# A change to a kernel

A Trainium2 kernel in raw Bass. Each change is traced through the code before it is run; then its result is given, and at the end why.

## The inputs

From the reference program:

~~~python
kernel_name = 'mk_xattn_ffn_d1_seqx_r4_bff9a6'
~~~

The reference program's inputs, by name, type and shape:

~~~text
x: float32 [8, 112, 256]
ctx_1024: float32 [8, 375, 256]
mask_Bx1xSxS2_ff0: float32 [8, 1, 112, 375]
L0_xattn_wo_w: float32 [256, 256]
L0_xattn_wo_b: float32 [256]
L0_ffn_gw: float32 [256, 32]
L0_ffn_gb: float32 [32]
L0_ffn_w1: float32 [32, 256, 128]
L0_ffn_b1: float32 [32, 128]
L0_ffn_w3: float32 [32, 256, 128]
L0_ffn_b3: float32 [32, 128]
L0_ffn_w2: float32 [32, 128, 256]
L0_ffn_b2: float32 [32, 256]
L0_ffn_sw1: float32 [256, 256]
L0_ffn_sb1: float32 [256]
L0_ffn_sw3: float32 [256, 256]
L0_ffn_sb3: float32 [256]
L0_ffn_sw2: float32 [256, 256]
L0_ffn_sb2: float32 [256]
~~~

## The kernel

This version passes the check below. Parts that the changes do not touch are left out, as marked.

~~~python
from contextlib import ExitStack
import concourse.bass as bass
from concourse import mybir
ALU = mybir.AluOpType
ACT = mybir.ActivationFunctionType
AX = mybir.AxisListType
F32 = mybir.dt.float32
F32R = mybir.dt.float32r
U32 = mybir.dt.uint32
I32 = mybir.dt.int32
P = 128
BANK = 512
HEADS = 16
TOPK = 4
KEEP_GROUPS = 4
GROUPS = 8
EPS = 1e-5
BIG = 3.0e38
def xattn_moe_kernel(nc, x, ctx, mask, wo_w, wo_b, gw, gb, w1, b1, w3, b3, w2, b2,
                     sw1, sb1, sw3, sb3, sw2, sb2, out):
    B, S, D = x.shape
    SK = ctx.shape[1]
    SKE = SK + SK % 2
    KT = 3
    KP = SK // KT
    DH = D // HEADS
    DK = D // P
    E, _, INTER = w1.shape
    VC = 32
    NSH = sw1.shape[1] // INTER
    NE = E + NSH
    GE = E // GROUPS
    T = B * S
    NCH = 2
    CB = B // NCH
    CT = CB * S
    assert KP * KT == SK and INTER == P and DK == 2 and DH == 16 and NSH == 2 and CT <= BANK and B % 2 == 0
    HPQ = 4
    QPB = HEADS // HPQ
    NQ = B * QPB
    RING = 2 * HPQ
    WARM = 6
    POOL_HEADS, ACT_HEADS = (0, 1, 2), (3,)
    def ring_units():
        units = [("k0", 0), ("q", 0), ("k1", 0)]
        for p in range(NQ + 1):
            if p:
                units += [("prob", HPQ * (p - 1) + j) for j in range(HPQ)]
            units += closing(p)
        return units + [("ctxT", B - 1)]
    def closing(p):
        b, r = p // QPB, p % QPB
        if p < NQ and r < 3 and b + 1 < B:
            return [(("k0", "k1", "q")[r], b + 1)]
        if p < NQ and r == 3 and b:
            return [("ctxT", b - 1)]
        return []
    UNIT = {u: n for n, u in enumerate(ring_units())}
    PART = P
    NBLK = -(-((TOPK * T + E * (PART - 1)) // PART) * PART // P)
    NWORD = -(-NBLK * P // (4 * PART))
    LIM = -(-T // PART)
    SHARES = (4, 2, 2, 2)
    STEP = 32
    N_ZERO = -(-NBLK // 4)
    DR = D + 8
    TAG = D + TOPK
    xs = nc.dram_tensor("expert_rows", (NBLK * P, DR), F32, kind="Internal").ap()
    ys = nc.dram_tensor("expert_out", (TOPK * T + NBLK * P, D), F32, kind="Internal").ap()
    with ExitStack() as st:
        def sb(name, shape, dt=F32):
            return st.enter_context(nc.sbuf_tensor(name, shape, dt))
        def sem(name):
            return st.enter_context(nc.semaphore(name))
        ps = st.enter_context(nc.psum_tensor("ps", [P, 8, BANK], F32))
        ident = sb("ident", [P, P])
        normed = sb("normed", [S, B, DR])
        x2 = sb("x2", [S, B, D])
        gw_sb = sb("gw_sb", [P, DK, E])
        gb_sb = sb("gb_sb", [S, E])
        b1T = sb("b1T", [P, NE])
        b3T = sb("b3T", [P, NE])
        b2a = sb("b2a", [NE, D])
        stats = sb("stats", [S, B, 6])
        mv = sb("mv", [S, B, 2])
        veps = sb("veps", [S, B])
        std = sb("std", [S, B])
        rstd = sb("rstd", [S, B])
        w13 = sb("w13", [P, DK, E, 2 * INTER])
        w2s = sb("w2s", [P, E, D])
        sw13 = sb("sw13", [P, DK, NSH, 2 * INTER])
        sw2s = sb("sw2s", [P, NSH, D])
        zero = sb("zero", [P, 4 * D])
        xf = sb("xf", [P, DK, T])
        slot_i = sb("slot_i", [P, NBLK], I32)
        slot = sb("slot", [P, NBLK])
        tag_i = sb("tag_i", [S, B], I32)
        empty = sb("empty", [P, NBLK, DR - D])
        x0_in = sem("x0_in")
        x_in = sem("x_in")
        const_in = sem("const_in")
        bias_in = sem("bias_in")
        wo_in = sem("wo_in")
        ctx_in = [sem("ctx_in0"), sem("ctx_in1")]
        mask_in = [sem("mask_in0"), sem("mask_in1")]
        ident_zero = sem("ident_zero")
        ident_ok = sem("ident_ok")
        half_ok = sem("half_ok")
        b2_zero = sem("b2_zero")
        values_zero = sem("values_zero")
        ones_ok = sem("ones_ok")
        bias_T = sem("bias_T")
# ... lines 113 to 115 left out
        dve_step2 = sem("dve_step2")
        q_ok = sem("q_ok")
        values_ok = sem("values_ok")
        ring_full = sem("ring_full")
# ... lines 120 to 131 left out
        var_ok = sem("var_ok")
        std_ok = sem("std_ok")
# ... lines 134 to 144 left out
        S_BANK, T_BANK, SUM_BANK, AUX_BANK = 0, HPQ, HPQ + 2, HPQ + 3
        LOGITS = SUM_BANK
        def route(pe, b):
            for k in range(DK):
                ins = nc.tensor.matmul(ps[0:S, LOGITS, b * E:(b + 1) * E], xf[:, k, b * S:(b + 1) * S],
                                       gw_sb[:, k, :], start=(k == 0), stop=(k == DK - 1))
            return ins
        def attention(block, sba):
            x_sb = sba("x_sb", [S, B, D])
            wo_raw = sba("wo_raw", [P, DK, D])
            woT = sba("woT", [P, DK, D])
            wob = sba("wob", [S, D])
            b1r = sba("b1r", [NE, P])
            b3r = sba("b3r", [NE, P])
            ctx_sb = sba("ctx_sb", [KP, 2, KT, D])
            mask_sb = sba("mask_sb", [S, 2, SK])
            vaug = sba("vaug", [KP, 2, KT, HEADS, VC])
            kT = sba("kT", [P, 2, DK, SK])
            qT = sba("qT", [P, 2, DK, 2, S])
            half = sba("half", [P, 2])
            z = sba("z", [S, RING, SK])
            zmax = sba("zmax", [S, RING])
            pT = sba("pT", [KP, RING, KT * S])
            sums = sba("sums", [P, QPB * S])
            rsum = sba("rsum", [S, HEADS])
            att = sba("att", [S, D])
            attT = sba("attT", [P, DK, S])
            prj = sba("prj", [S, D])
            @block.sync
            def _(sp):
                def load_context(b):
                    sp.dma_start(ctx_sb[:, b % 2], ctx[b].rearrange("(t p) d -> p t d", p=KP)).then_inc(ctx_in[b % 2], 16)
                def load_mask(b):
                    sp.dma_start(mask_sb[:, b % 2], mask[b, 0]).then_inc(mask_in[b % 2], 16)
                sp.dma_start(x_sb[:, 0, :], x[0]).then_inc(x0_in, 16)
                load_context(0)
                load_mask(0)
                sp.dma_start(x_sb[:, 1:B, :], x[1:B].rearrange("b s d -> s b d")).then_inc(x_in, 16)
                load_context(1)
                load_mask(1)
                sp.dma_start(b1r[0:NSH, :], sb1.rearrange("(t p) -> t p", p=P)).then_inc(bias_in, 16)
                sp.dma_start(b1r[NSH:NE, :], b1).then_inc(bias_in, 16)
                sp.dma_start(b3r[0:NSH, :], sb3.rearrange("(t p) -> t p", p=P)).then_inc(bias_in, 16)
                sp.dma_start(b3r[NSH:NE, :], b3).then_inc(bias_in, 16)
                sp.dma_start(wo_raw[:], wo_w.rearrange("(t p) d -> p t d", p=P)).then_inc(wo_in, 16)
                sp.dma_start(wob[:], wo_b.rearrange("(o d) -> o d", o=1).to_broadcast([S, D])).then_inc(const_in, 16)
                sp.dma_start(gw_sb[:], gw.rearrange("(t p) e -> p t e", p=P)).then_inc(const_in, 16)
                sp.dma_start(gb_sb[:], gb.rearrange("(o d) -> o d", o=1).to_broadcast([S, E])).then_inc(const_in, 16)
                sp.wait_ge(b2_zero, 1)
                sp.dma_start(b2a[0:E, :], b2).then_inc(const_in, 16)
                sp.dma_start(b2a[E:E + 1, :], sb2.rearrange("(o d) -> o d", o=1)).then_inc(const_in, 16)
                def load_shared():
                    for which, w in ((0, sw1), (1, sw3)):
                        for k in range(DK):
                            sp.dma_start(sw13[:, k, :, which * INTER:(which + 1) * INTER],
                                         w.rearrange("(k p) (t i) -> k p t i", p=P, i=INTER)[k]).then_inc(shared_in, 16)
                    sp.dma_start(sw2s[:], sw2.rearrange("(t p) d -> p t d", p=P)).then_inc(shared_in, 16)
                def load_weights(n):
                    if n < 2 * DK:
                        which, k = n // DK, n % DK
                        sp.dma_start(w13[:, k, :, which * INTER:(which + 1) * INTER],
                                     (w1, w3)[which].rearrange("e (k p) i -> k p e i", p=P)[k]).then_inc(weights_in, 16)
                    else:
                        half = slice((n - 2 * DK) * E // 2, (n - 2 * DK + 1) * E // 2)
                        sp.dma_start(w2s[:, half, :], w2[half].rearrange("e i d -> i e d")).then_inc(weights_in, 16)
                def clear_rows(n):
                    deep = min(4, NBLK - 4 * n)
                    sp.dma_start(xs[4 * n * P:(4 * n + deep) * P, 0:D].rearrange("(p r) d -> p r d", p=P),
                                 zero[:, 0:deep * D].rearrange("p (r d) -> p r d", d=D)).then_inc(xs_zero, 16)
                load_shared()
                sp.wait_ge(zero_ok, 1)
                sp.wait_ge(empty_ok, 3)
                sp.dma_start(xs.rearrange("(j p) d -> p j d", p=P)[:, :, D:DR], empty[:]).then_inc(xs_zero, 16)
                for b in range(2, B):
                    sp.wait_ge(ring_full, UNIT["k1", b - 2] + 1)
                    sp.wait_ge(values_ok, b - 1)
                    load_context(b)
                    sp.wait_ge(masked, HEADS * (b - 1))
                    load_mask(b)
                    load_weights(b - 2)
                    for n in range(N_ZERO * (b - 2) // (B - 2), N_ZERO * (b - 1) // (B - 2)):
                        clear_rows(n)
            @block.gpsimd
            def _(pool):
                pool.memset(ident[:], 0.0).then_inc(ident_zero, 1)
                pool.wait_ge(ident_zero, 1)
                pool.affine_select(out=ident[:], in_=ident[:], compare_op=ALU.not_equal, fill=1.0, base=0,
                                   pattern=[[-1, P]], channel_multiplier=1).then_inc(ident_ok, 1)
                pool.memset(b2a[:], 0.0).then_inc(b2_zero, 1)
                pool.memset(zero[:], 0.0).then_inc(zero_ok, 1)
                pool.iota(slot_i[:], [[P, NBLK]], base=0, channel_multiplier=1).then_inc(places, 1)
                pool.iota(tag_i[:], [[S, B]], base=0, channel_multiplier=1).then_inc(places, 1)
                pool.memset(normed[:, :, D:DR], 0.0).then_inc(places, 1)
                pool.memset(empty[:], -1.0).then_inc(empty_ok, 1)
                pool.wait_ge(places, 3)
                pool.tensor_copy(slot[:], slot_i[:]).then_inc(places, 1)
                pool.tensor_copy(normed[:, :, TAG], tag_i[:]).then_inc(tags_ok, 1)
                pool.wait_ge(places, 4)
                pool.wait_ge(empty_ok, 1)
                pool.tensor_copy(empty[:, :, 0], slot[:]).then_inc(empty_ok, 1)
                pool.tensor_scalar(empty[:, :, TOPK], slot[:], float(TOPK * T), None, ALU.add).then_inc(empty_ok, 1)
                pool.memset(vaug[:], 0.0).then_inc(values_zero, 1)
                pool.wait_ge(values_zero, 1)
                pool.memset(vaug[:, :, :, :, DH:DH + 1].rearrange("p a t h c -> p (a t h) c"), 1.0).then_inc(ones_ok, 1)
                pool.wait_ge(ones_ok, 1)
                def values(b):
                    pool.wait_ge(ctx_in[b % 2], 16 * (b // 2 + 1))
                    if b >= 2:
                        pool.wait_ge(valued, QPB * (b - 1))
                    pool.tensor_copy(vaug[:, b % 2, :, :, 0:DH],
                                     ctx_sb[:, b % 2].rearrange("p t (h c) -> p t h c", c=DH)).then_inc(values_ok, 1)
                for p in range(NQ):
                    for j in POOL_HEADS:
                        n = HPQ * p + j
                        pool.wait_ge(masked, n + 1)
                        pool.tensor_scalar(z[:, n % RING, :], z[:, n % RING, :], -1.0, zmax[:, n % RING:n % RING + 1],
                                           ALU.mult, ALU.add).then_inc(by_pool, 1)
                    if p == 0:
                        values(0)
                    elif p % QPB == 2 and p // QPB + 1 < B:
                        values(p // QPB + 1)
            @block.tensor
            def _(pe):
                def warm(n, bank=SUM_BANK):
                    for _ in range(n):
                        nc.tensor.matmul(ps[:, bank, :].rearrange("p (r c) -> p r c", c=P), ident[:],
                                         ident[:].unsqueeze(1).to_broadcast([P, BANK // P, P]), start=True, stop=True)
                def bank_of(unit):
                    n = UNIT[unit]
                    if n >= 2:
                        pe.wait_ge(ring_read, n - 1)
                    return ps[:, T_BANK + n % 2, :]
                def turn_keys(b, t):
                    bank = bank_of((f"k{t}", b))
                    if t == 0:
                        pe.wait_ge(ctx_in[b % 2], 16 * (b // 2 + 1))
                    for c in range(KT):
                        ins = nc.tensor.transpose(bank[:, c * KP:(c + 1) * KP], ctx_sb[:, b % 2, c, t * P:(t + 1) * P],
                                                  ident[0:KP, 0:KP])
                    ins.then_inc(ring_full, 1)
                def turn_queries(b):
                    bank = bank_of(("q", b))
                    pe.wait_ge(q_ok, b + 1)
                    for t in range(DK):
                        ins = nc.tensor.transpose(bank[:, t * S:(t + 1) * S], normed[:, b, t * P:(t + 1) * P],
                                                  ident[0:S, 0:S])
                    ins.then_inc(ring_full, 1)
                def turn_att(b):
                    bank = bank_of(("ctxT", b))
                    pe.wait_ge(att_ok, 2 * b + 2)
                    for k in range(DK):
                        ins = nc.tensor.transpose(bank[:, k * S:(k + 1) * S], att[:, k * P:(k + 1) * P], ident[0:S, 0:S])
                    ins.then_inc(ring_full, 1)
# ... lines 298 to 308 left out
                def close(p):
                    for kind, b in closing(p):
                        if kind == "q":
                            turn_queries(b)
                        elif kind == "ctxT":
                            turn_att(b)
                        else:
                            turn_keys(b, int(kind[1]))
                def score(p):
                    b, g = p // QPB, p % QPB
                    if g == 0:
                        pe.wait_ge(ring_read, max(UNIT["q", b], UNIT["k0", b]) + 1)
                    if g == 2:
                        pe.wait_ge(ring_read, UNIT["k1", b] + 1)
                    if p:
                        pe.wait_ge(masked, HPQ * p)
                    for j in range(HPQ):
                        rows = slice(32 * j, 32 * j + 32)
                        nc.tensor.matmul(ps[0:S, S_BANK + j, 0:SK], qT[rows, b % 2, g // 2, g % 2, :],
                                         kT[rows, b % 2, g // 2, :], start=True, stop=True).then_inc(scores, 1)
# ... lines 329 to 349 left out
                    for g in range(QPB):
                        ins = nc.tensor.transpose(ps[0:S, AUX_BANK, g * P:(g + 1) * P], sums[:, g * S:(g + 1) * S], ident[:])
                    ins.then_inc(turned, 1)
                def project(b):
                    pe.wait_ge(ring_read, UNIT["ctxT", b] + 1)
                    pe.wait_ge(att_ok, 2 * b + 2)
                    for k in range(DK):
                        ins = nc.tensor.matmul(ps[0:S, AUX_BANK, 0:D], attT[:, k, :], woT[:, k, :],
                                               start=(k == 0), stop=(k == DK - 1))
                    ins.then_inc(projected, 1)
                pe.wait_ge(ident_ok, 1)
                warm(WARM)
                turn_keys(0, 0)
                warm(1)
                turn_queries(0)
                warm(1)
                turn_keys(0, 1)
                warm(1)
                for p in range(NQ + 2):
                    if p < NQ:
                        score(p)
                    if p < 2:
                        warm(2)
                    if p == 0:
                        pe.wait_ge(bias_in, 16 * 4)
                        nc.tensor.transpose(ps[:, AUX_BANK, 0:NE], b1r[:], ident[0:NE, 0:NE])
                        nc.tensor.transpose(ps[:, AUX_BANK, P:P + NE], b3r[:], ident[0:NE, 0:NE]).then_inc(bias_T, 1)
                    if p == 1:
                        pe.wait_ge(bias_copied, 2)
                        pe.wait_ge(wo_in, 16)
                        for t in range(DK):
                            for k in range(DK):
                                ins = nc.tensor.transpose(ps[:, AUX_BANK, (k * DK + t) * P:(k * DK + t + 1) * P],
                                                          wo_raw[:, t, k * P:(k + 1) * P], ident[:])
                        ins.then_inc(bias_T, 1)
                    if p % QPB == 0 and p >= 2 * QPB:
                        project(p // QPB - 2)
                    if p % QPB == 2 and p > QPB:
                        turn_sums(p // QPB - 1)
                    for j in range(HPQ):
# ... lines 390 to 394 left out
                pe.wait_ge(masked, HPQ * NQ)
                warm(2, S_BANK)
                turn_sums(B - 1)
                warm(2, S_BANK)
                turn_att(B - 1)
                warm(1, S_BANK)
                project(B - 1)
                for c, own_batches in ((0, range(0, B // 2)), (1, range(B // 2, B - 1))):
# ... lines 403 to 410 left out
                    if b in (0, B // 2):
                        pe.wait_ge(xf_by_act, 2 if b == 0 else 4)
                    route(pe, b)
            @block.scalar
            def _(act):
                def copy_keys(b, t):
                    n = UNIT[f"k{t}", b]
                    act.wait_ge(ring_full, n + 1)
                    nc.scalar.copy(kT[:, b % 2, t, :], ps[:, T_BANK + n % 2, 0:SK]).then_inc(ring_read, 1)
                def copy_queries(b):
                    n = UNIT["q", b]
                    act.wait_ge(ring_full, n + 1)
                    if b == 0:
                        act.wait_ge(half_ok, 2)
                    for par in range(2):
                        ins = nc.scalar.activation(qT[:, b % 2, :, par, :],
                                                   ps[:, T_BANK + n % 2, 0:DK * S].rearrange("p (t s) -> p t s", t=DK),
                                                   ACT.Copy, scale=half[:, par:par + 1])
                    ins.then_inc(ring_read, 1)
                def copy_att(b):
                    n = UNIT["ctxT", b]
                    act.wait_ge(ring_full, n + 1)
                    nc.scalar.copy(attT[:].rearrange("p k s -> p (k s)"),
                                   ps[:, T_BANK + n % 2, 0:DK * S]).then_inc(ring_read, 1)
                def copy_sums(b):
                    act.wait_ge(valued, QPB * (b + 1))
                    nc.scalar.copy(sums[:], ps[:, SUM_BANK, 0:QPB * S]).then_inc(sums_ok, 1)
                def weigh(n):
                    at = UNIT["prob", n]
                    act.wait_ge(ring_full, at + 1)
                    nc.scalar.activation(pT[:, n % RING, :], ps[0:KP, T_BANK + at % 2, 0:KT * S],
                                         ACT.Exp).then_inc(ring_read, 1)
                def roots(lo, hi, turn):
                    act.wait_ge(var_ok, turn)
                    nc.scalar.activation(std[:, lo:hi], veps[:, lo:hi], ACT.Sqrt).then_inc(std_ok, 1)
                roots(0, 1, 1)
                def lower(p):
                    for j in ACT_HEADS:
                        n = HPQ * p + j
                        act.wait_ge(masked, n + 1)
                        nc.scalar.activation(z[:, n % RING, :], z[:, n % RING, :], ACT.Identity, scale=-1.0,
                                             bias=zmax[:, n % RING:n % RING + 1]).then_inc(by_act, 1)
                copy_keys(0, 0)
                copy_queries(0)
                copy_keys(0, 1)
                roots(1, B, 2)
                for p in range(NQ + 1):
                    for j in range(HPQ):
                        if p:
                            weigh(HPQ * (p - 1) + j)
                        if j == 1 and p % QPB == 1 and p > QPB:
                            copy_sums(p // QPB - 1)
                    for kind, b in closing(p):
                        if kind == "q":
                            copy_queries(b)
                        elif kind == "ctxT":
                            copy_att(b)
                        else:
                            copy_keys(b, int(kind[1]))
                    if p < NQ:
                        lower(p)
                copy_sums(B - 1)
                roots(0, B - 1, 3)
                copy_att(B - 1)
                for n, (lo, hi, k) in enumerate(((0, B // 2, 0), (0, B // 2, 1), (B // 2, B - 1, 0), (B // 2, B - 1, 1))):
                    act.wait_ge(xT_full, n + 1)
                    nc.scalar.copy(xf[:, k, lo * S:hi * S], ps[:, n, 0:(hi - lo) * S]).then_inc(xf_by_act, 1)
                roots(B - 1, B, 4)
            @block.vector
            def _(dve):
                made = {"n": 0}
                def then_wait(ins):
                    made["n"] += 1
                    ins.then_inc(dve_step, 1)
                    dve.wait_ge(dve_step, made["n"])
                def variances(lo, hi):
                    for b in range(lo, hi):
                        ins = nc.vector.bn_aggr(mv[:, b, :], stats[:, b, :])
                    then_wait(ins)
                    nc.vector.tensor_scalar(veps[:, lo:hi], mv[:, lo:hi, 1], EPS, None, ALU.add).then_inc(var_ok, 1)
                def inverses(lo, hi, turn):
                    dve.wait_ge(std_ok, turn)
                    then_wait(nc.vector.reciprocal(rstd[:, lo:hi], std[:, lo:hi]))
                def normalise(b, src, done):
                    nc.vector.tensor_scalar(normed[:, b, 0:D], src[:, b, :], mv[:, b, 0:1], rstd[:, b:b + 1],
                                            ALU.subtract, ALU.mult).then_inc(done, 1)
                def mask_and_max(p):
                    b = p // QPB
                    if p % QPB == 0:
                        dve.wait_ge(mask_in[b % 2], 16 * (b // 2 + 1))
                    for j in range(HPQ):
                        n = HPQ * p + j
                        dve.wait_ge(scores, n + 1)
                        nc.vector.tensor_tensor_reduce(
                            out=z[:, n % RING, :], in0=ps[0:S, S_BANK + j, 0:SK], in1=mask_sb[:, b % 2, :],
                            scale=-1.0, scalar=BIG, op0=ALU.add, op1=ALU.min,
                            accum_out=zmax[:, n % RING:n % RING + 1]).then_inc(masked, 1)
                def divide(b):
                    dve.wait_ge(turned, b + 1)
                    then_wait(nc.vector.reciprocal(
                        rsum[:], ps[0:S, AUX_BANK, :].rearrange("s (h c) -> s h c", c=VC)[:, :, DH]))
                    for t in range(DK):
                        nc.vector.tensor_tensor(
                            att[:, t * P:(t + 1) * P].rearrange("s (j e c) -> s e j c", e=2, c=DH),
                            ps[0:S, AUX_BANK, 2 * t * P:2 * (t + 1) * P].rearrange("s (e j c) -> s e j c", e=2, c=VC)[:, :, :, 0:DH],
                            rsum[:, 8 * t:8 * t + 8].rearrange("s (e j) -> s e j", e=2).unsqueeze(3).to_broadcast([S, 2, 4, DH]),
                            ALU.mult).then_inc(att_ok, 1)
                def residual(b):
                    if b == 0:
                        dve.wait_ge(const_in, 16 * 5)
                    dve.wait_ge(projected, b + 1)
                    nc.vector.tensor_tensor(prj[:], ps[0:S, AUX_BANK, 0:D], wob[:], ALU.add).then_inc(prj_ok, 1)
                    dve.wait_ge(prj_ok, b + 1)
                    then_wait(nc.vector.scalar_tensor_tensor(x2[:, b, :], prj[:], 0.0, x_sb[:, b, :], ALU.max, ALU.add))
                    then_wait(nc.vector.bn_stats(stats[:, b, :], x2[:, b, :]))
                dve.wait_ge(ident_ok, 1)
                for par in range(2):
                    nc.vector.tensor_reduce(half[:, par:par + 1],
                                            ident[:].rearrange("p (j o c) -> p o j c", o=2, c=DH)[:, par], AX.XY,
                                            ALU.add).then_inc(half_ok, 1)
                dve.wait_ge(x0_in, 16)
                then_wait(nc.vector.bn_stats(stats[:, 0, :], x_sb[:, 0, :]))
                variances(0, 1)
                inverses(0, 1, 1)
                normalise(0, x_sb, q_ok)
                dve.wait_ge(x_in, 16)
                for b in range(1, B):
                    ins = nc.vector.bn_stats(stats[:, b, :], x_sb[:, b, :])
                then_wait(ins)
                variances(1, B)
                for p in range(NQ + 1):
                    if p < NQ:
                        mask_and_max(p)
                    if p == 0:
                        inverses(1, B, 2)
                    if p < B - 1:
                        normalise(p + 1, x_sb, q_ok)
                    if p == 0:
                        dve.wait_ge(bias_T, 1)
                        nc.vector.tensor_copy(b1T[:], ps[:, AUX_BANK, 0:NE]).then_inc(bias_copied, 1)
                        nc.vector.tensor_copy(b3T[:], ps[:, AUX_BANK, P:P + NE]).then_inc(bias_copied, 1)
                    if p == 1:
                        dve.wait_ge(bias_T, 2)
                        nc.vector.tensor_copy(woT[:].rearrange("p k d -> p (k d)"), ps[:, AUX_BANK, :]).then_inc(wo_copied, 1)
                    if p % QPB == 2 and p > QPB:
                        divide(p // QPB - 1)
                    if p % QPB == 0 and p >= 2 * QPB:
                        residual(p // QPB - 2)
                divide(B - 1)
                variances(0, B - 1)
                inverses(0, B - 1, 3)
                for b in range(B - 1):
                    normalise(b, x2, xn_ok)
                residual(B - 1)
                variances(B - 1, B)
                inverses(B - 1, B, 4)
                normalise(B - 1, x2, xn_ok)
        gate_step = dve_step2
        scale_in = sem("scale_in")
        lmax_ok = sem("lmax_ok")
        probs_ok = sem("probs_ok")
        const_ok = sem("const_ok")
        ones_ok2 = sem("ones_ok2")
        h1_full = sem("h1_full")
        h3_full = sem("h3_full")
        silu_ok = sem("silu_ok")
        hs_ok = sem("hs_ok")
        sel_ok = sem("sel_ok")
# ... lines 579 to 611 left out
        def experts(block, sbe):
# ... lines 613 to 653 left out
            pack = sbe("pack", [4 * NWORD, NWORD])
            word_i = sbe("word_i", [1, NWORD], I32)
            places5 = sbe("places5", [P, 4])
            hs = sbe("hs", [P, NSH, T])
# ... lines 658 to 666 left out
            BY_DVE, BY_PE = range(0, B // 2), range(B // 2, B)
# ... lines 668 to 675 left out
            def owner_of(words, n):
                return (words[n // 4] >> (5 * (n % 4))) & (E - 1)
            MARKS_AT, TO_AT = 6, 5
            GATES_AT = 10
            DIAG_AT = GATES_AT + 3 * TOPK + 1
            def next_rows(j):
                if j < TOPK - 2:
                    return range(j + 1, j + 2)
                if j == TOPK - 2:
                    return range(j + 1, j + 3)
                return range(j + 2, min(j + 3, NBLK))
            T_BANKS, U_BANKS, H_BANK, Y_BANKS = (4, 5), (6, 7), 0, (2, 3)
            @block.sync
            def _(sp):
                sp.dma_start(b13[:, :, 0:INTER], b1.rearrange("(o e) i -> o e i", o=1).to_broadcast([P, E, INTER])).then_inc(scale_in, 16)
                sp.dma_start(b13[:, :, INTER:2 * INTER], b3.rearrange("(o e) i -> o e i", o=1).to_broadcast([P, E, INTER])).then_inc(scale_in, 16)
                def load(j):
                    if j >= 4:
                        sp.wait_ge(xg_turned, j - 3)
                    sp.dma_start(xg[:, j % 4, :], xs[P * j:P * (j + 1), 0:D]).then_inc(xg_in[j % 4], 16)
                sp.wait_ge(hs_ok, 2 * NSH)
                for j in range(NBLK):
                    if j < TOPK:
                        sp.wait_ge(scattered[TOPK - 1 - j], 16 * B)
                    load(j)
                    if j == MARKS_AT:
                        sp.dma_start(marks[:], xs.rearrange("(j p) d -> p j d", p=P)[:, :, D:DR]).then_inc(marks_in, 16)
                for r in reversed(range(TOPK)):
                    for q in range(4):
                        sp.wait_ge(y_sent[q], 16 * len(range(q, NBLK - r, 4)))
                    wide = B // SHARES[r]
                    for c in range(SHARES[r]):
                        sp.dma_start(rows[:, r * B + c * wide:r * B + (c + 1) * wide, :],
                                     ys[r * T + c * wide * S:r * T + (c + 1) * wide * S, :].rearrange("(b s) d -> s b d", s=S)
                                     ).then_inc(rows_in[r][c], 16)
                for b in range(B):
                    if b in BY_DVE:
                        sp.wait_ge(summed, (TOPK - 1) * len(BY_DVE) + b + 1)
                    else:
                        sp.wait_ge(moved, b - BY_PE.start + 1)
                    sp.dma_start(out[b], x2[:, b, :]).then_inc(out_sent, 16)
                sp.wait_ge(out_sent, 16 * B)
            @block.gpsimd
            def _(pool):
                pool.memset(restart[:], 1.0).then_inc(const_ok, 1)
                pool.memset(restart_g[:], 1.0).then_inc(const_ok, 1)
                pool.memset(cw[:], 1.0).then_inc(const_ok, 1)
                pool.memset(ones1[:], 1.0).then_inc(ones_ok2, 1)
                pool.wait_ge(const_ok, 3)
                pool.memset(restart[:, :, 0:1], 0.0).then_inc(const_ok, 1)
                pool.memset(restart_g[:, :, 0:1], 0.0).then_inc(const_ok, 1)
                pool.wait_ge(ones_ok2, 1)
                pool.affine_select(out=earlier1[:], in_=ones1[:, 0:S], compare_op=ALU.is_gt, fill=0.0, base=0,
                                   pattern=[[1, S]], channel_multiplier=-1).then_inc(ones_ok2, 1)
                pool.tensor_copy(ones[:], ones1[:]).then_inc(ones_ok2, 1)
                pool.wait_ge(ones_ok2, 3)
                pool.tensor_copy(earlier[:], earlier1[:]).then_inc(ones_ok2, 1)
                pool.wait_ge(slots_ok, 2)
                pool.wait_ge(xs_zero, 16 * (N_ZERO + 1))
                for r in reversed(range(TOPK)):
                    for b in range(B):
                        pool.indirect_dma_start(xs, bass.IndirectOffsetOnAxis(ap=slots[:, b, r:r + 1], axis=0),
                                                normed[:, b, :], None).then_inc(scattered[r], 16)
                pool.wait_ge(to_ok, 1)
                for j in range(NBLK):
                    pool.wait_ge(y_ok, j + 1)
                    pool.indirect_dma_start(ys, bass.IndirectOffsetOnAxis(ap=to[:, j:j + 1], axis=0),
                                            y_sb[:, j % 4, :], None).then_inc(y_sent[j % 4], 16)
            @block.tensor
            def _(pe):
# ... lines 746 to 811 left out
                def turn_h(j):
                    pe.wait_ge(h_ok, j + 1)
                    if j >= 2:
                        pe.wait_ge(hT_ok, j - 1)
                    nc.tensor.transpose(ps[:, H_BANK + j % 2, 0:P], hh[:, j % 2, :], ident[:]).then_inc(h_turned, 1)
# ... lines 817 to 840 left out
                def fill(n):
                    for _ in range(n):
                        nc.tensor.matmul(ps[:, H_BANK, :].rearrange("p (r c) -> p r c", c=P), ident[:],
                                         ident[:].unsqueeze(1).to_broadcast([P, BANK // P, P]), start=True, stop=True)
# ... lines 845 to 858 left out
            @block.scalar
            def _(act):
                act.wait_ge(xT_full, 5)
                nc.scalar.copy(xf[:, :, (B - 1) * S:B * S], ps[:, 5, 0:DK * S].rearrange("p (k s) -> p k s", k=DK)).then_inc(xf_by_act, 1)
                act.wait_ge(lmax_ok, 1)
                nc.scalar.activation(ex[:], lg[:], ACT.Exp).then_inc(probs_ok, 1)
                for u in range(2 * NSH):
                    act.wait_ge(h1_full, u + 1)
                    if u >= 2:
                        act.wait_ge(hs_ok, u - 1)
                    nc.scalar.activation(sil[:, u % 2, :], ps[:, 2 * (u % 2), 0:CT], ACT.Silu,
                                         bias=b1T[:, u // NCH:u // NCH + 1]).then_inc(silu_ok, 1)
                for c in range(NCH):
                    act.wait_ge(cw_turned, c + 1)
                    nc.scalar.copy(cwT[:, c * CT:(c + 1) * CT], ps[0:NE, (4, 7)[c], 0:CT]).then_inc(cwT_ok, 1)
                def copy_rows(j):
                    act.wait_ge(xg_turned, j + 1)
                    nc.scalar.copy(xgT[:, j % 4].rearrange("p k s -> p (k s)"), ps[:, T_BANKS[j % 2], 0:D]).then_inc(xgT_ok, 1)
                def turn_weights(n):
                    act.wait_ge(gates_ok, n % TOPK + 1)
                    nc.scalar.activation(diag[:, n, :], ident[0:S, 0:S], ACT.Copy,
                                         scale=gate[:, BY_PE.start + n // TOPK, n % TOPK:n % TOPK + 1]).then_inc(diag_ok, 1)
                def silu(j):
                    act.wait_ge(biased, j + 1)
                    nc.scalar.activation(sg[:, j % 2, :], hb[:, j % 2, 0:INTER], ACT.Silu).then_inc(silued, 1)
                copy_rows(0)
                for j in range(NBLK + 1):
                    if j >= 1:
                        act.wait_ge(h_turned, j)
                        nc.scalar.copy(hT[:, (j - 1) % 4, :], ps[:, H_BANK + (j - 1) % 2, 0:P]).then_inc(hT_ok, 1)
                    if j < TOPK - 1:
                        silu(j)
                    for n in next_rows(j):
                        copy_rows(n)
                    if TOPK - 1 <= j < NBLK:
                        silu(j)
                    if DIAG_AT <= j < DIAG_AT + len(BY_PE) * TOPK:
                        turn_weights(j - DIAG_AT)
                for b in BY_PE:
                    act.wait_ge(added, len(BY_PE) * (TOPK - 1) + b - BY_PE.start + 1)
                    nc.scalar.copy(x2[:, b, :], ps[0:S, b, 0:D]).then_inc(moved, 1)
            @block.vector
            def _(dve):
                steps = {"n": 0}
                def chained(ins):
                    steps["n"] += 1
                    ins.then_inc(gate_step, 1)
                    dve.wait_ge(gate_step, steps["n"])
                TT = nc.vector.tensor_tensor
                def over_e(ap, shape):
                    return ap.unsqueeze(2).to_broadcast(shape)
                def shared_h(u):
                    t, c = u // NCH, u % NCH
                    dve.wait_ge(h3_full, u + 1)
                    dve.wait_ge(silu_ok, u + 1)
                    nc.vector.scalar_tensor_tensor(hs[:, t, c * CT:(c + 1) * CT], ps[:, 2 * (u % 2) + 1, 0:CT], b3T[:, t:t + 1],
                                                   sil[:, u % 2, :], ALU.add, ALU.mult).then_inc(hs_ok, 1)
                for f in range(4):
                    nc.vector.memset(places5[:, f:f + 1], float(E ** f))
                chained(nc.vector.memset(over[:, 0:4 * NWORD // LIM + 1, :], 1.0))
                apart = mine[:].rearrange("s b e -> s (b e)")[0:4 * NWORD, 0:4 * NWORD].rearrange("p (n f) -> p n f", f=4)
                chained(TT(apart, ident[0:4 * NWORD, 0:4 * NWORD].rearrange("p (n f) -> p n f", f=4),
                           places5[0:4 * NWORD].unsqueeze(1).to_broadcast([4 * NWORD, NWORD, 4]), ALU.mult))
                chained(nc.vector.tensor_reduce(pack[:], apart, AX.X, ALU.add))
                unit = over[:].rearrange("p e l -> p (e l)")[:, 0:4 * NWORD]
                chained(nc.vector.tensor_tensor_scan(count1[:], unit, unit, 0.0, ALU.mult, ALU.add))
                chained(nc.vector.tensor_scalar(copies[:], count1[:, 0:TOPK], -1.0, float(T), ALU.add, ALU.mult))
                chained(nc.vector.tensor_scalar(full[:], count1[:, 0:LIM], -1.0, float(PART), ALU.add, ALU.mult))
                dve.wait_ge(logits_ok, 1)
                chained(TT(lg[:], ps[0:S, LOGITS, 0:B * E].rearrange("s (b e) -> s b e", e=E),
# ... lines 929 to 933 left out
                chained(nc.vector.reciprocal(lmax[:], esum[:]))
                chained(TT(sc[:], ex[:], over_e(lmax[:], [S, B, E]), ALU.mult))
                four = sc[:].rearrange("s b (g f) -> s (b g) f", f=GE)
                TT(pmax[:], four[:, :, 0:2], four[:, :, 2:4], ALU.max)
# ... lines 938 to 943 left out
                def choose(chosen, values, width, count, starts):
# ... lines 945 to 956 left out
                    chained(nc.vector.tensor_tensor_scan(pf, starts[:].rearrange("s b w -> s (b w)"),
                                                         eq.rearrange("s b w -> s (b w)"), 0.0, ALU.mult, ALU.add))
                    pf3 = pf.rearrange("s (b w) -> s b w", w=width)
                    chained(TT(pf3, pf3, over_e(n_above[:], [S, B, width]), ALU.add))
                    chained(nc.vector.scalar_tensor_tensor(eq, pf3, float(count), eq, ALU.is_le, ALU.mult))
                    chosen_by = TT(chosen, ab, eq, ALU.add)
                    return chosen_by
                dve.wait_ge(const_ok, 5)
                dve.wait_ge(ones_ok2, 4)
                chained(choose(keep[:], gs[:], GROUPS, KEEP_GROUPS, restart_g))
                chained(nc.vector.tensor_scalar(keepm[:], keep[:], -1.0, None, ALU.add))
                k4 = keep[:].rearrange("s b g -> s (b g)").unsqueeze(2).to_broadcast([S, B * GROUPS, GE])
                km4 = keepm[:].rearrange("s b g -> s (b g)").unsqueeze(2).to_broadcast([S, B * GROUPS, GE])
                m4 = msc[:].rearrange("s b (g f) -> s (b g) f", f=GE)
                chained(TT(m4, four, k4, ALU.mult))
                chained(TT(m4, m4, km4, ALU.add))
                choose(sel[:], msc[:], E, TOPK, restart).then_inc(sel_ok, 1)
                dve.wait_ge(sel_ok, 1)
                TT(cw[:, :, 0:E], sc[:], sel[:].bitcast(F32), ALU.mult).then_inc(cw_ok, 1)
                shared_h(0)
                shared_h(1)
# ... lines 978 to 981 left out
                chained(nc.vector.memset(base1[:], 1.0))
                chained(nc.vector.tensor_tensor_scan(ends[:], base1[:], blocks[:], 0.0, ALU.mult, ALU.add))
                chained(nc.vector.tensor_scalar(free[:], ends[:, E - 1:E], -1.0, float(NBLK), ALU.mult, ALU.add))
                chained(nc.vector.tensor_scalar(ends[:], ends[:], free[:], None, ALU.add))
                chained(TT(blocks[:], ends[:], blocks[:], ALU.subtract))
                chained(nc.vector.tensor_scalar(base1[:], blocks[:], float(PART), 1.0, ALU.mult, ALU.add))
                chained(TT(key[:], ps[0:S, 5, 0:B * E].rearrange("s (b e) -> s b e", e=E),
                           base1[0:S].unsqueeze(1).to_broadcast([S, B, E]), ALU.add))
                chained(TT(key[:], key[:], sel[:].bitcast(F32), ALU.mult))
                for b in range(B):
                    ins = nc.vector.max(best[:, b, :], key[:, b, :])
                chained(ins)
                nc.vector.tensor_scalar(slots[:], best[:, :, 0:TOPK], -1.0, None, ALU.add).then_inc(slots_ok, 1)
                nc.vector.tensor_scalar(normed[:, :, D:D + TOPK], best[:, :, 0:TOPK], -1.0, None, ALU.add).then_inc(slots_ok, 1)
                chained(nc.vector.tensor_scalar(passed[:], ends[0:4 * NWORD], slot[0:4 * NWORD, 0:1], None, ALU.is_le))
                chained(nc.vector.tensor_reduce(owner[:], passed[:], AX.X, ALU.add))
                nc.vector.tensor_scalar(owner[:], owner[:], float(E - 1), None, ALU.min).then_inc(owner_ok, 1)
                shared_h(2)
                shared_h(3)
# ... lines 1001 to 1007 left out
                def copy_y(j):
                    dve.wait_ge(down_done, j + 1)
                    if j >= 4:
                        dve.wait_ge(y_sent[j % 4], 16 * (j // 4))
                    nc.vector.tensor_copy(y_sb[:, j % 4, :], ps[:, Y_BANKS[j % 2], 0:D]).then_inc(y_ok, 1)
                def weigh_copies(n):
# ... lines 1014 to 1016 left out
                    elif n % 3 == 1:
                        chained(TT(mine[:], mine[:], cw[:, :, 0:E], ALU.mult))
                    else:
                        nc.vector.tensor_reduce(gate[:, :, r], mine[:], AX.X, ALU.add).then_inc(gates_ok, 1)
                def results_go():
                    dve.wait_ge(marks_in, 16)
                    chained(TT(own_copy[:], marks[:, :, 0:TOPK], over_e(slot[:], [P, NBLK, TOPK]), ALU.is_equal))
                    chained(TT(own_copy[:], own_copy[:], copies[:].unsqueeze(1).to_broadcast([P, NBLK, TOPK]), ALU.mult))
                    chained(nc.vector.tensor_reduce(copy_no[:], own_copy[:], AX.X, ALU.add))
                    TT(to[:], copy_no[:], marks[:, :, TOPK], ALU.add).then_inc(to_ok, 1)
                dve.wait_ge(scale_in, 16 * 2)
                for j in range(NBLK + 3):
# ... lines 1029 to 1038 left out
                    if j < NBLK:
                        dve.wait_ge(silued, j + 1)
                        TT(hh[:, j % 2, :], hb[:, j % 2, INTER:2 * INTER], sg[:, j % 2, :], ALU.mult).then_inc(h_ok, 1)
                dve.wait_ge(acc_ok, B)
                dve.wait_ge(gates_ok, TOPK)
                for n, r in enumerate(reversed(range(TOPK))):
                    for b in BY_DVE:
# ... lines 1046 to 1048 left out
                        nc.vector.scalar_tensor_tensor(x2[:, b, :], rows[:, r * B + b, :], gate[:, b, r:r + 1],
                                                       x2[:, b, :], ALU.mult, ALU.add).then_inc(summed, 1)
        with ExitStack() as own_tiles:
            attention(own_tiles.enter_context(nc.Block()), lambda n, s, d=F32: own_tiles.enter_context(nc.sbuf_tensor(n, s, d)))
        with ExitStack() as own_tiles:
            experts(own_tiles.enter_context(nc.Block()), lambda n, s, d=F32: own_tiles.enter_context(nc.sbuf_tensor(n, s, d)))
_INS = ["x", "ctx_1024", "mask_Bx1xSxS2_ff0", "L0_xattn_wo_w", "L0_xattn_wo_b", "L0_ffn_gw", "L0_ffn_gb",
        "L0_ffn_w1", "L0_ffn_b1", "L0_ffn_w3", "L0_ffn_b3", "L0_ffn_w2", "L0_ffn_b2", "L0_ffn_sw1",
        "L0_ffn_sb1", "L0_ffn_sw3", "L0_ffn_sb3", "L0_ffn_sw2", "L0_ffn_sb2"]
def kernel(**inputs):
# ... lines 1059 to 1064 left out
    for name in _INS:
        a = _np.ascontiguousarray(inputs[name])
        arrays[f"in_{name}"] = a
        args.append(nc.dram_tensor(f"in_{name}", a.shape, _mybir.dt.from_np(a.dtype), kind="ExternalInput").ap())
    shape = inputs["x"].shape
    args.append(nc.dram_tensor("out_x", shape, _mybir.dt.float32, kind="ExternalOutput").ap())
# ... lines 1071 to 1074 left out
~~~

## The check

Each version is built for the chip and then run in the instruction-level simulator with its race detector on. The run must end, and the outputs must be finite and agree with the reference within bounds. A version can fail by a data race, a semaphore race, a deadlock, NaN or inf, wrong values, a read of memory that it has not written, or a refusal by the build. The simulator fills memory that was never written with NaN and refuses most reads of bytes that still belong to an earlier tile. The race detector takes semaphore waits and drains, with what follows from them, as order. Queue order serves between TensorE's matmuls and transposes, except in the row-tile case below; on another engine it does not order a compute instruction's write after an earlier compute instruction's read, whatever the distance. It also counts as data races, when nothing orders them, two engines on one PSUM bank and 32-partition quadrant, reads included; two matmuls from different row tiles of one tiling mode into one bank and quadrant; and two Pool instructions in which different Q7 cores both read or both write the same 16 partitions, the cores being counted from each operand's start partition. A wait on an engine's compute instruction covers its earlier compute instructions. Most reads of SBUF or PSUM bytes last written under another tensor's name are refused, padding included.

## Change 1, to the kernel above

~~~diff
--- before.py
+++ after.py
@@ -15,6 +15,7 @@
 KEEP_GROUPS = 4
 GROUPS = 8
 EPS = 1e-5
+NEWTON = 4
 BIG = 3.0e38
 def xattn_moe_kernel(nc, x, ctx, mask, wo_w, wo_b, gw, gb, w1, b1, w3, b3, w2, b2,
                      sw1, sb1, sw3, sb3, sw2, sb2, out):
@@ -39,10 +40,11 @@
     QPB = HEADS // HPQ
     NQ = B * QPB
     RING = 2 * HPQ
-    WARM = 6
+    WARM = 2
     POOL_HEADS, ACT_HEADS = (0, 1, 2), (3,)
+    BIAS_AT, WO_AT = 3, 5
     def ring_units():
-        units = [("k0", 0), ("q", 0), ("k1", 0)]
+        units = [("q", 0), ("k0", 0), ("k1", 0)]
         for p in range(NQ + 1):
             if p:
                 units += [("prob", HPQ * (p - 1) + j) for j in range(HPQ)]
@@ -86,6 +88,7 @@
         veps = sb("veps", [S, B])
         std = sb("std", [S, B])
         rstd = sb("rstd", [S, B])
+        newton_t = sb("newton_t", [S, B])
         w13 = sb("w13", [P, DK, E, 2 * INTER])
         w2s = sb("w2s", [P, E, D])
         sw13 = sb("sw13", [P, DK, NSH, 2 * INTER])
@@ -97,6 +100,7 @@
         tag_i = sb("tag_i", [S, B], I32)
         empty = sb("empty", [P, NBLK, DR - D])
         x0_in = sem("x0_in")
+        x1_in = sem("x1_in")
         x_in = sem("x_in")
         const_in = sem("const_in")
         bias_in = sem("bias_in")
@@ -179,14 +183,15 @@
                 sp.dma_start(x_sb[:, 0, :], x[0]).then_inc(x0_in, 16)
                 load_context(0)
                 load_mask(0)
-                sp.dma_start(x_sb[:, 1:B, :], x[1:B].rearrange("b s d -> s b d")).then_inc(x_in, 16)
                 load_context(1)
-                load_mask(1)
+                sp.dma_start(x_sb[:, 1, :], x[1]).then_inc(x1_in, 16)
+                sp.dma_start(x_sb[:, 2:B, :], x[2:B].rearrange("b s d -> s b d")).then_inc(x_in, 16)
                 sp.dma_start(b1r[0:NSH, :], sb1.rearrange("(t p) -> t p", p=P)).then_inc(bias_in, 16)
                 sp.dma_start(b1r[NSH:NE, :], b1).then_inc(bias_in, 16)
                 sp.dma_start(b3r[0:NSH, :], sb3.rearrange("(t p) -> t p", p=P)).then_inc(bias_in, 16)
                 sp.dma_start(b3r[NSH:NE, :], b3).then_inc(bias_in, 16)
                 sp.dma_start(wo_raw[:], wo_w.rearrange("(t p) d -> p t d", p=P)).then_inc(wo_in, 16)
+                load_mask(1)
                 sp.dma_start(wob[:], wo_b.rearrange("(o d) -> o d", o=1).to_broadcast([S, D])).then_inc(const_in, 16)
                 sp.dma_start(gw_sb[:], gw.rearrange("(t p) e -> p t e", p=P)).then_inc(const_in, 16)
                 sp.dma_start(gb_sb[:], gb.rearrange("(o d) -> o d", o=1).to_broadcast([S, E])).then_inc(const_in, 16)
@@ -359,22 +364,19 @@
                     ins.then_inc(projected, 1)
                 pe.wait_ge(ident_ok, 1)
                 warm(WARM)
+                turn_queries(0)
                 turn_keys(0, 0)
-                warm(1)
-                turn_queries(0)
-                warm(1)
                 turn_keys(0, 1)
-                warm(1)
                 for p in range(NQ + 2):
                     if p < NQ:
                         score(p)
-                    if p < 2:
-                        warm(2)
                     if p == 0:
+                        warm(1)
+                    if p == BIAS_AT:
                         pe.wait_ge(bias_in, 16 * 4)
                         nc.tensor.transpose(ps[:, AUX_BANK, 0:NE], b1r[:], ident[0:NE, 0:NE])
                         nc.tensor.transpose(ps[:, AUX_BANK, P:P + NE], b3r[:], ident[0:NE, 0:NE]).then_inc(bias_T, 1)
-                    if p == 1:
+                    if p == WO_AT:
                         pe.wait_ge(bias_copied, 2)
                         pe.wait_ge(wo_in, 16)
                         for t in range(DK):
@@ -450,10 +452,10 @@
                         act.wait_ge(masked, n + 1)
                         nc.scalar.activation(z[:, n % RING, :], z[:, n % RING, :], ACT.Identity, scale=-1.0,
                                              bias=zmax[:, n % RING:n % RING + 1]).then_inc(by_act, 1)
+                nc.scalar.activation(std[:, 1:2], std[:, 0:1], ACT.Exp)
+                copy_queries(0)
                 copy_keys(0, 0)
-                copy_queries(0)
                 copy_keys(0, 1)
-                roots(1, B, 2)
                 for p in range(NQ + 1):
                     for j in range(HPQ):
                         if p:
@@ -470,12 +472,12 @@
                     if p < NQ:
                         lower(p)
                 copy_sums(B - 1)
-                roots(0, B - 1, 3)
+                roots(0, B - 1, 2)
                 copy_att(B - 1)
                 for n, (lo, hi, k) in enumerate(((0, B // 2, 0), (0, B // 2, 1), (B // 2, B - 1, 0), (B // 2, B - 1, 1))):
                     act.wait_ge(xT_full, n + 1)
                     nc.scalar.copy(xf[:, k, lo * S:hi * S], ps[:, n, 0:(hi - lo) * S]).then_inc(xf_by_act, 1)
-                roots(B - 1, B, 4)
+                roots(B - 1, B, 3)
             @block.vector
             def _(dve):
                 made = {"n": 0}
@@ -483,10 +485,24 @@
                     made["n"] += 1
                     ins.then_inc(dve_step, 1)
                     dve.wait_ge(dve_step, made["n"])
-                def variances(lo, hi):
+                def gather(lo, hi, src):
+                    for b in range(lo, hi):
+                        ins = nc.vector.bn_stats(stats[:, b, :], src[:, b, :])
+                    then_wait(ins)
+                def aggregate(lo, hi):
                     for b in range(lo, hi):
                         ins = nc.vector.bn_aggr(mv[:, b, :], stats[:, b, :])
                     then_wait(ins)
+                def newton(lo, hi):
+                    v, y, t = veps[:, lo:hi], rstd[:, lo:hi], newton_t[:, lo:hi]
+                    then_wait(nc.vector.tensor_scalar(v, mv[:, lo:hi, 1], EPS, None, ALU.add))
+                    then_wait(nc.vector.tensor_scalar(y.bitcast(I32), v.bitcast(I32), -0.5, float(0x5F3759DF), ALU.mult, ALU.add))
+                    for _ in range(NEWTON):
+                        then_wait(nc.vector.scalar_tensor_tensor(t, y, -0.5, y, ALU.mult, ALU.mult))
+                        then_wait(nc.vector.tensor_tensor(t, t, v, ALU.mult))
+                        then_wait(nc.vector.scalar_tensor_tensor(y, t, 1.5, y, ALU.add, ALU.mult))
+                def variances(lo, hi):
+                    aggregate(lo, hi)
                     nc.vector.tensor_scalar(veps[:, lo:hi], mv[:, lo:hi, 1], EPS, None, ALU.add).then_inc(var_ok, 1)
                 def inverses(lo, hi, turn):
                     dve.wait_ge(std_ok, turn)
@@ -533,23 +549,31 @@
                 variances(0, 1)
                 inverses(0, 1, 1)
                 normalise(0, x_sb, q_ok)
-                dve.wait_ge(x_in, 16)
-                for b in range(1, B):
-                    ins = nc.vector.bn_stats(stats[:, b, :], x_sb[:, b, :])
-                then_wait(ins)
-                variances(1, B)
                 for p in range(NQ + 1):
                     if p < NQ:
                         mask_and_max(p)
                     if p == 0:
-                        inverses(1, B, 2)
-                    if p < B - 1:
-                        normalise(p + 1, x_sb, q_ok)
-                    if p == 0:
+                        dve.wait_ge(x1_in, 16)
+                        gather(1, 2, x_sb)
+                        aggregate(1, 2)
+                    if p == 1:
+                        newton(1, 2)
+                        normalise(1, x_sb, q_ok)
+                    if p == 2:
+                        dve.wait_ge(x_in, 16)
+                        gather(2, 5, x_sb)
+                    if p == 3:
+                        gather(5, B, x_sb)
+                        aggregate(2, B)
+                    if p == 4:
+                        newton(2, B)
+                    if 4 <= p < B + 2:
+                        normalise(p - 2, x_sb, q_ok)
+                    if p == BIAS_AT:
                         dve.wait_ge(bias_T, 1)
                         nc.vector.tensor_copy(b1T[:], ps[:, AUX_BANK, 0:NE]).then_inc(bias_copied, 1)
                         nc.vector.tensor_copy(b3T[:], ps[:, AUX_BANK, P:P + NE]).then_inc(bias_copied, 1)
-                    if p == 1:
+                    if p == WO_AT:
                         dve.wait_ge(bias_T, 2)
                         nc.vector.tensor_copy(woT[:].rearrange("p k d -> p (k d)"), ps[:, AUX_BANK, :]).then_inc(wo_copied, 1)
                     if p % QPB == 2 and p > QPB:
@@ -558,12 +582,12 @@
                         residual(p // QPB - 2)
                 divide(B - 1)
                 variances(0, B - 1)
-                inverses(0, B - 1, 3)
+                inverses(0, B - 1, 2)
                 for b in range(B - 1):
                     normalise(b, x2, xn_ok)
                 residual(B - 1)
                 variances(B - 1, B)
-                inverses(B - 1, B, 4)
+                inverses(B - 1, B, 3)
                 normalise(B - 1, x2, xn_ok)
         gate_step = dve_step2
         scale_in = sem("scale_in")
~~~

### Trace

1. Hunks in order.
- `NEWTON = 4`: a constant.
- `WARM` 6→2; `BIAS_AT, WO_AT = 3, 5`; ring order is now q, k0, k1 for batch 0.
- New tile `newton_t [S, B]` and new semaphore `x1_in`.
- Sync: the x load splits into batch 1 (`x1_in`) and batches 2..B-1 (`x_in`); `load_mask(1)` moves later.
- PE: turn order is queries, keys 0, keys 1; there are fewer warm matmuls on SUM_BANK; the bias and wo transposes through AUX_BANK move to p=3 and p=5.
- ACT: new `activation(std[:, 1:2], std[:, 0:1], ACT.Exp)`; copies reordered; `roots(1, B, 2)` removed; later turns become 2 and 3.
- DVE: `gather`, `aggregate` and `newton` added on stats, mv, veps, rstd and newton_t; statistics and normalising are spread over p=0..B+1; inverse turns renumbered; bias and wo copies moved.

2. Ring order. UNIT gives q0=0, k0=1, k1=2. PE issues `turn_queries(0)`, `turn_keys(0, 0)`, `turn_keys(0, 1)`, using banks T+0, T+1, T+0. The third waits `ring_read >= 1`, met by ACT's `copy_queries(0)`, which waits `ring_full >= 1`. ACT then copies k0 at ring_full 2 and k1 at 3. `score(0)` waits `max(0, 1) + 1 = 2` and g=2 waits 3. Sync's b=2 context load waits `UNIT["k1", 0] + 1 = 3`. The counts match.

3. Loads. Does any reader of x batch 1 miss its wait? DVE does `dve.wait_ge(x1_in, 16)` before `gather(1, 2, x_sb)`, and `x_in` before `gather(2, 5, x_sb)`. Each semaphore takes one DMA and 16 is its full count. Mask slot 1 still has its own `mask_in[1]`, waited at p=4. No reader is left uncovered.

4. Semaphore turns. var_ok increments come from `variances(0, 1)`, `(0, B-1)` and `(B-1, B)`, giving 1, 2, 3. `roots` waits 1, 2, 3, std_ok follows as 1, 2, 3, and `inverses` waits 1, 2, 3. The removed turn 2 went on both sides.

5. Newton on DVE. Is each read after write waited for? `aggregate(1, 2)` ends in `then_wait`; v, y, t and every iteration step go through `then_wait`. The integer seed takes the bits of v times -0.5 plus 0x5F3759DF in fp32, which is near 1e9 and rounded by tens of units, harmless as a seed. It is written through an int32 view and each iteration does t = -0.5·y·y, t·v, (t+1.5)·y, the inverse square root step. Four steps converge. All operands are SBUF, 4-byte, starting at partition 0. `newton_t` is written before it is read, under its own name.

6. Normalise order. q_ok must rise in batch order: b=0 before the loop, b=1 at p=1, then p=4..B+1 gives b=2..B-1. `turn_queries(1)` belongs to closing(2) and `turn_queries(2)` to closing(6); DVE's p=1 does not depend on the first, nor its p=4 on the second. `rstd[:, 2:B]` is complete at p=4 before the first of those reads. mv for batch 1 is not touched by `aggregate(2, B)`. No cycle shows.

7. AUX_BANK. At p=3 PE writes the bias transposes after `score(3)`, which needs masked 12, from DVE p=2. DVE at p=3 masks, then waits bias_T 1. PE at p=5 waits `bias_copied >= 2` before overwriting the bank, and DVE waits bias_T 2. The next user is `turn_sums(0)` at p=6. Score(6) waits ring_read 9, which ACT raises, and masked 24, which comes before DVE's woT copy at p=5, so the protection must lie in the left-out opening of turn_sums; nothing is ranked on it. The remaining warm matmuls on SUM_BANK write it under PE queue order before any values.

8. The new ACT instruction and its neighbours. Before it, `roots(0, 1, 1)` runs `act.wait_ge(var_ok, 1)` and then `activation(std[:, 0:1], veps[:, 0:1], ACT.Sqrt).then_inc(std_ok, 1)`. Between that call and the new line stands only the definition of `lower`, which emits nothing. Next comes `nc.scalar.activation(std[:, 1:2], std[:, 0:1], ACT.Exp)`. Its input std[:, 0:1] is exactly the Sqrt's output.

9. Does anything order this read after the write? std_ok is waited only by DVE in `inverses`; ACT never waits on it. No drain is issued. ACT's previous wait, var_ok 1, precedes the Sqrt and says nothing about its completion. The strict FIFO of ACT is issue order. The Trainium skill's VectorE page warns that a same-engine read after write without a semaphore returns stale data, and names a ScalarE accumulator output used by the next op as a measured case. The check takes semaphore waits and drains as order, and neither stands between the two. The pair is an unordered write and read of one SBUF column, adjacent on ACT, on every schedule.

10. Could the Exp be harmless as a table preload? Its output std[:, 1:2] is read by nobody before `roots(0, B - 1, 2)` overwrites it, and that overwrite comes after waits on `masked`, which follow ACT's later ring_read increments. So values do not suffer. The race in the input remains. If the read ran early, std[:, 0:1] would never have been written, a second face of the same fault.

11. Weighing. Ring counts, turns, loads and Newton close by steps 2 to 6; the AUX_BANK hand-over rests on unseen lines. The certain fault is the Exp reading std[:, 0:1] with no wait after the Sqrt, met near the start of ACT's stream. The forecast is a data race on std, before any output is compared.

Verdict before the run: it fails with a data race (chance of passing: 5 in 100).

### Result

The version failed with a data race.

~~~text
RaceCondition: Single-core race (core 0)
READ(std) without proper synchronization with prior op WRITE(std) which is Activation instruction #1, but this READ is only synchronized with Activation instructions through #0.
Prior Instruction I-1884 : ACT Activation wait:S[var_ok]>=1 out=[dt.float32@std_set:[[8, 112], [1, 1]]] in=[dt.float32@veps_set:[[8, 112], [1, 1]], 0, 1, 0] func=ActivationFunctionType.Sqrt  update:S[std_ok]++1
Current Instruction I-1885 : ACT Activation out=[dt.float32@std_set+1:[[8, 112], [1, 1]]] in=[dt.float32@std_set:[[8, 112], [1, 1]], 0, 1, 0] func=ActivationFunctionType.Exp 
~~~

## Trying a fix

Steps 8 and 9 found this fault. The message's I-1885 is the Exp reading column 0 of `std`; I-1884 is the Sqrt that writes it and raises `std_ok`, which is Activation #1, while the read is covered only through #0. ACT needs a wait for `std_ok` at 1 between them.

~~~diff
--- before.py
+++ after.py
@@ -453,4 +453,5 @@
                         nc.scalar.activation(z[:, n % RING, :], z[:, n % RING, :], ACT.Identity, scale=-1.0,
                                              bias=zmax[:, n % RING:n % RING + 1]).then_inc(by_act, 1)
+                act.wait_ge(std_ok, 1)
                 nc.scalar.activation(std[:, 1:2], std[:, 0:1], ACT.Exp)
                 copy_queries(0)
~~~

The Sqrt raises `std_ok` on completion, so the Exp reads finished data. The Sqrt waits only for `var_ok` 1, so no cycle arises, and the second increment of `std_ok` follows this wait in ACT's stream. The later overwrite of `std[:, 1:2]` follows waits on `masked`. The main risk is a fault hidden so far: the AUX_BANK hand-over at p=5 to 6, likely guarded in the left-out opening of `turn_sums`, or the integer-view seed. Chance of passing: 85 in 100.

The patched version passed the check.

The run confirms that `act.wait_ge(std_ok, 1)` removes the reported race and that no further one shows in the check; the patched version was not run on a chip. The patch cures the fault. It gives up only the chance of issuing the Exp before the Sqrt completes. Reading `veps[:, 0:1]`, already covered by the wait for `var_ok` at 1, would be another place to mend. The forecast's guard in `turn_sums` is a guess at left-out lines.

## Why change 1 failed

The deciding rule comes from the check: issue order on ACT does not order a read after a write; a semaphore wait or a drain must. Before the change no such Exp stood there, and the reader of the Sqrt's column was DVE, which waits for `std_ok` in `inverses`.

The VectorE page calls a same-engine read after write unsafe on trn2, measured on ScalarE for an accumulator output used as the next `scale`. This ordinary input is not that case. Here, however, `std[:, 1:2]` is read by nothing until `roots(0, B - 1, 2)` rewrites it, so a stale Exp reaches no output. By the code, only the checker objects; a chip was not run.

The trace in hindsight. The forecast of the trace was right for the true cause. Steps 8 and 9 decided it, and step 10 rightly found the Exp's output unused. Step 7 left the hand-over of AUX_BANK to `turn_sums(0)` open: `masked` 24 does precede the woT copy of p=5, and the opening of `turn_sums` is left out. Its remark that the warm matmuls precede any values also leans on left-out lines. The patched version keeps these lines unchanged and passes, which settles both doubts for the check, as it does the ring order, the semaphore turns and Newton.

To carry over. When a dummy activation is added to ScalarE, for instance one that seems meant to bring in a table early, check which instruction last wrote its input: if it is an earlier one on the same engine, look between them for a semaphore wait that covers that write, or for a drain, even where the result is thrown away.
